# A change to a kernel

A Trainium2 kernel in raw Bass. Each change is traced through the code before it is run; then its result is given, and at the end why.

## The inputs

The reference program's inputs, by name, type and shape:

~~~text
L0_attn_x: float32 [2, 2048, 256]
L0_attn_Wq: float32 [256, 256]
L0_attn_bq: float32 [256]
L0_attn_Wk: float32 [256, 256]
L0_attn_Wv: float32 [256, 256]
L0_attn_bv: float32 [256]
L0_attn_Wo: float32 [256, 256]
L0_attn_bo: float32 [256]
L0_attn_lna_w: float32 [256]
L0_attn_lnc_w: float32 [16]
L0_attn_lnd_w: float32 [16]
L0_attn_Wlq: float32 [16, 16]
L0_attn_blq: float32 [16]
L0_attn_Wlk: float32 [16, 16]
L0_attn_blk: float32 [16]
L0_attn_Wlv: float32 [16, 16]
L0_attn_blv: float32 [16]
L0_attn_temp: float32 []
L0_attn_threshold: float32 []
L0_attn_factor: float32 []
L0_ffn_ln1_g: float32 [256]
L0_ffn_ln1_b: float32 [256]
L0_ffn_ln2_g: float32 [256]
L0_ffn_ln2_b: float32 [256]
L0_ffn_w_qkv: float32 [256, 768]
L0_ffn_w_o: float32 [256, 256]
L0_ffn_w_gate: float32 [256, 8]
L0_ffn_w1: float32 [8, 256, 1024]
L0_ffn_b1: float32 [8, 1024]
L0_ffn_w2: float32 [8, 1024, 256]
L0_ffn_b2: float32 [8, 256]
~~~

## The kernel

This version passes the check below. Parts that the changes do not touch are left out, as marked.

~~~python
# ... lines 1 to 9 stand in the diff
P = 128
B, T, D, H = 2, 2048, 256, 16
HD = D // H
HALVES = D // P
HG = P // HD
NG = B * HALVES
N = B * T
CH = 512
CPB = T // CH
NC = N // CH
TPC = CH // P
KT = T // P
ITERS = 3
TA = H
# ... lines 24 to 29 stand in the diff
QKS = HD ** -0.25
STACK = 6 * HD
ROWS = STACK + 3
Q_PARTS = (0, 0, 0, 1, 1, 2)
K_PARTS = (0, 1, 2, 0, 1, 0)
VW = 2 * HD
COLS = ["bq0", "bq1", "bv0", "bv1", "lna0", "lna1", "g1_0", "g1_1", "c1_0", "c1_1",
        "g2_0", "g2_1", "c2_0", "c2_1", "lnc", "lnd", "blq", "blk", "blv", "temp", "thr", "fac"]
COL = {n: i for i, n in enumerate(COLS)}
class Signal:
    def __init__(self, sem):
        self.sem, self.n = sem, 0
class Queues:
    ENGINES = ("tensor", "vector", "scalar", "gpsimd", "sync")
    def __init__(self, new_sem):
        self.q = {e: [] for e in self.ENGINES}
        self.seen = {e: {} for e in self.ENGINES}
# ... lines 47 to 54 stand in the diff
            if w is None:
                continue
            sig, v = w
            if self.seen[eng].get(sig, 0) < v:
# ... lines 59 to 67 stand in the diff
        return (sig, sig.n) if mark else None
    def dma_on(self, signal, dst, src, waits=()):
        need = self._waits("sync", waits)
# ... lines 71 to 85 stand in the diff
            if sem is not None:
                ins.then_inc(sem, by)
def build_program(nc, a, out):
    ctx = ExitStack()
    with ctx:
        def sem(name):
            return ctx.enter_context(nc.semaphore(name))
        Q = Queues(sem)
        def sb(stack, name, shape, dt=F32):
            return stack.enter_context(nc.sbuf_tensor(name, shape, dt))
        def dram(name, shape, dt=F32):
            return nc.dram_tensor(name, shape, dt, kind="Internal").ap()
        psum = ctx.enter_context(nc.psum_tensor("psum", [P, 8 * CH], F32))
        banks = [psum[:, i * CH:(i + 1) * CH] for i in range(8)]
        bank_free = [None] * 8
        o_ffn = dram("o_ffn", [NG, P, T])
        parts = [{k: dram(f"parts_{k}{i}", [3, P, T], BF16) for k in "qk"} for i in range(NG)]
        x1_d = dram("x1_d", [N, D])
        cst = sb(ctx, "cst", [P, 7 * P])
        ident, bmean, center, mask_s, mask_t, ones, same = (cst[:, i * P:(i + 1) * P] for i in range(7))
        cols = sb(ctx, "cols", [P, len(COLS)])
        ident_bf = sb(ctx, "ident_bf", [P, P], BF16)
        mask_s_bf = sb(ctx, "mask_s_bf", [P, P], BF16)
        mask_t_bf = sb(ctx, "mask_t_bf", [P, P], BF16)
        eps_col = sb(ctx, "eps_col", [P, 1])
        wlin = {k: sb(ctx, f"wl_{k}", [P, P]) for k in "qkv"}
        wnq = sb(ctx, "wnq", [P, ITERS])
        ts_tmp = sb(ctx, "ts_tmp", [P, 4])
        diff_cols = sb(ctx, "diff_cols", [P, 1])
        flag = sb(ctx, "flag", [P, 4])
        v_stack = ExitStack()
# ... lines 117 to 123 stand in the diff
        m_blocks = []
        m_zero = None
        for k in "qkv":
            m_zero = Q.op("vector", lambda e, k=k: e.memset(wlin[k][:, :], 0.0))
        blocks_in = Signal(sem("blocks_in"))
        for k in "qkv":
            for g in range(HG):
                s = slice(g * HD, (g + 1) * HD)
# ... lines 132 to 155 left out
        def norm4(st, src, dst, waits, free=()):
            m = None
            for j in range(TPC):
                m = Q.op("vector", lambda e, j=j: e.bn_stats(st[:, j, 0:6], src[:, j, :]), list(waits) + list(free),
                         mark=j == TPC - 1)
            mv = None
            for j in range(TPC):
                mv = Q.op("vector", lambda e, j=j: e.bn_aggr(st[:, j, 6:8], st[:, j, 0:6]), [m], mark=j == TPC - 1)
            s1 = Q.op("scalar", lambda e: e.activation(st[:, :, 8], st[:, :, 7], ACT.Ln, bias=eps_col[:, :]), [mv, m_eps])
            s2 = Q.op("scalar", lambda e: e.activation(st[:, :, 8], st[:, :, 8], ACT.Exp, scale=-0.5), [s1])
            for j in range(TPC):
                m = Q.op("vector", lambda e, j=j: e.tensor_scalar(dst[:, j, :], src[:, j, :], st[:, j, 6:7],
                                                                 st[:, j, 8:9], ALU.subtract, ALU.mult), [s2, mv],
                         mark=j == TPC - 1)
            return m
        def transpose4(src, dst, b0, scales, biases, waits, free):
            marks = []
            for h in range(HALVES):
                bk = b0 + h
                for j in range(TPC):
                    m = Q.op("tensor", lambda e, h=h, j=j, bk=bk: e.transpose(
                        banks[bk][:, j * P:(j + 1) * P], src[:, j, h * P:(h + 1) * P], ident),
                        list(waits) + [bank_free[bk], m_small], mark=j == TPC - 1)
                kw = {} if biases is None else {"bias": biases[h]}
                bank_free[bk] = Q.op("scalar", lambda e, h=h, bk=bk, kw=kw: e.activation(
# ... lines 181 to 187 stand in the diff
            w_in = {k: sb(st1, f"w{k}_sb", [P, HALVES, D]) for k in "qkvo"}
            wqkv = sb(st1, "wqkv", [P, HALVES, 3 * D])
            bo4 = sb(st1, "bo4", [P, TPC, D])
            y_first = sb(st1, "y_first", [TA, B, D])
            weights_in = Signal(sem("weights_in"))
            xs = sb(st1, "xs", [B * TA, D])
# ... lines 194 to 199 left out
            W = XB * TA
# ... lines 201 to 219 left out
            def first_attention():
# ... lines 221 to 247 left out
                for i, k in enumerate("qkv"):
                    for o in range(HALVES):
                        at = slice(i * W + o * B * TA, i * W + (o + 1) * B * TA)
# ... lines 251 to 306 left out
                    def bc(v):
                        return v[:, :].unsqueeze(2).to_broadcast([TA, XB * HG, TA])
# ... lines 309 to 452 left out
        def attention(bufs, heads, fillers, on_assembled, start):
            LEAD = 3
            AHEAD = KT + LEAD
            S_BANKS, T_BANKS, PV, MISC = ((0, 1), (2, 3)), (4, 5), 6, 7
# ... lines 457 to 464 left out
            def load_stack(n):
# ... lines 466 to 468 left out
                waits = [t_last.get(n - 3), s_last.get(n - 3)] + list(parts_stored[inst])
                for j in range(6):
                    rows = slice(hh * HD, (hh + 1) * HD)
                    dst = slice(j * HD, (j + 1) * HD)
                    Q.dma_on(sig, bufs["qst"][sl][dst, :], parts[inst]["q"][Q_PARTS[j], rows, :], waits)
                    stack_mark[n] = Q.dma_on(sig, bufs["kst"][sl][dst, :], parts[inst]["k"][K_PARTS[j], rows, :], waits)
# ... lines 475 to 544 left out
            def values(t):
                n, kt = t // KT, t % KT
                g, hh = heads[n]
                for r in range(CPB):
                    m0 = max(0, -((r - kt) // CPB))
                    if m0 >= KT // CPB:
                        continue
                    mov = bufs["p"][t % 3][:, :].rearrange("p (m r i) -> p r m i", r=CPB, i=P)[:, r, m0:, :]
                    m = Q.op("tensor", lambda e, r=r, m0=m0, mov=mov: e.matmul(
                        banks[PV][r * VW:(r + 1) * VW, m0 * P:CH], v_tok[:, g, kt, hh, :], mov,
                        start=kt == 0, stop=kt == KT - CPB + r),
                        [exp_mark[t], v_ready[g], bank_free[PV] if kt == 0 else None], mark=r == CPB - 1)
                pv_mark[t] = m
            def evacuate(n):
                inst, hh = heads[n]
                o = bufs["oev"][n % 2]
                bank_free[PV] = Q.op("scalar", lambda e: e.activation(o[:, :], banks[PV][:, :], ACT.Identity),
                                     [pv_mark[n * KT + KT - 1]] + list(oev_dma.get(n - 2, ())))
                marks = []
                rows = slice(hh * HD, (hh + 1) * HD)
                for r in range(CPB):
# ... lines 566 to 572 stand in the diff
            for t in range(-2 * KT, last_t + 1):
                if t % KT == 0 and 0 <= t // KT + 2 < n_heads:
                    load_stack(t // KT + 2)
                s = t + AHEAD
                todo = chunks(t % KT) if 0 <= t < last_t else []
                for c, off in todo[:2]:
# ... lines 579 to 599 left out
        bufs = {
            "stack_sig": [Signal(sem(f"stack_in{i}")) for i in range(3)],
            "nmax_sig": [Signal(sem(f"nmax_in{i}")) for i in range(3)],
# ... lines 603 to 617 left out
        assembled, asm_free, o_stored = {}, {}, {}
        def fin_stages(g):
# ... lines 620 to 622 left out
            for cc in range(CPB):
                at = slice(cc * CH, (cc + 1) * CH)
                for j in range(TPC):
                    def rec(cc=cc, j=j):
                        p = slice(cc * CH + j * P, cc * CH + (j + 1) * P)
                        Q.op("vector", lambda e: e.reciprocal(den[:, p], den[:, p]), assembled[g], mark=j == TPC - 1)
# ... lines 629 to 636 left out
        fillers = {}
        for g in range(NG):
            for i, f in enumerate(fin_stages(g)):
                fillers.setdefault(HG * KT * (g + 1) + 2 + i, []).append(f)
        attention(bufs, [(g, hh) for g in range(NG) for hh in range(HG)], fillers, assembled, mid_end)
        att2_end = [(s, s.n) for s in Q.done.values()] + [x for v in asm_free.values() for x in v]
# ... lines 643 to 677 stand in the diff
                for j in range(TPC):
# ... lines 679 to 709 stand in the diff
            for c in range(NC):
                if c + 1 < NC:
# ... lines 712 to 847 stand in the diff
    eye = np.eye(P, dtype=np.float32)
# ... lines 849 to 856 stand in the diff
    A = {k[len("L0_attn_"):]: np.asarray(v) for k, v in inputs.items() if k.startswith("L0_attn_")}
    G = {k[len("L0_ffn_"):]: np.asarray(v) for k, v in inputs.items() if k.startswith("L0_ffn_")}
    def halves(v):
        return [v[i * P:(i + 1) * P] for i in range(HALVES)]
    def per_head(v):
        return np.tile(v, HG)
    def everywhere(v):
        return np.broadcast_to(v, (P,))
    cols = np.stack(halves(A["bq"]) + halves(A["bv"]) + halves(A["lna_w"]) + halves(G["ln1_g"]) + halves(G["ln1_b"])
# ... lines 866 to 874 stand in the diff
        "w_qkv": G["w_qkv"], "w_o": G["w_o"], "w_gate": G["w_gate"], "w1": G["w1"], "w2": G["w2"], "b2": G["b2"],
        "b1": G["b1"].reshape(E_, FT, P).transpose(2, 0, 1).reshape(P, E_ * FT),
    }
    arrays = {f"in_{k}": np.ascontiguousarray(v) for k, v in arrays.items()}
    nc = _bacc.Bacc("TRN2", target_bir_lowering=False, num_devices=1)
    aps = {k[3:]: nc.dram_tensor(k, v.shape, mybir.dt.from_np(v.dtype), kind="ExternalInput").ap()
           for k, v in arrays.items()}
    res = nc.dram_tensor("out_0", (N, D), F32, kind="ExternalOutput").ap()
# ... lines 883 to 885 left out
~~~

## The check

Each version is built for the chip and then run in the instruction-level simulator with its race detector on. The run must end, and the outputs must be finite and agree with the reference within bounds. A version can fail by a data race, a semaphore race, a deadlock, NaN or inf, wrong values, a read of memory that it has not written, or a refusal by the build. The simulator fills memory that was never written with NaN and refuses most reads of bytes that still belong to an earlier tile.

## Change 1, to the kernel above

~~~diff
--- before.py
+++ after.py
@@ -1,9 +1,11 @@
-from contextlib import ExitStack
+from contextlib import ExitStack, contextmanager
 import numpy as np
 import concourse.bass as bass
 from concourse import mybir
 F32 = mybir.dt.float32
 BF16 = mybir.dt.bfloat16
+I32 = mybir.dt.int32
+U32 = mybir.dt.uint32
 ACT = mybir.ActivationFunctionType
 ALU = mybir.AluOpType
 AX_X = mybir.AxisListType.X
@@ -24,6 +26,8 @@
 XB = HALVES * B
 E_, F_ = 8, 1024
 FT = F_ // P
+BLK = 256
+BT = BLK // P
 EPS = 1e-5
 NEG = -3.0e38
 SM = 1.0 / float(np.sqrt(HD))
@@ -47,8 +51,8 @@
         self.new_sem = new_sem
         self.done = {}
         self.rings = {}
-    def phase(self, name):
-        self.done = {e: Signal(self.new_sem(f"{e}_done_{name}")) for e in self.ENGINES[:4]}
+    def phase(self, name, engines=ENGINES[:4]):
+        self.done = {e: Signal(self.new_sem(f"{e}_done_{name}")) for e in engines}
     def _waits(self, eng, waits):
         need = []
         for w in waits:
@@ -59,9 +63,9 @@
                 self.seen[eng][sig] = v
                 need.append((sig.sem, v))
         return need
-    def op(self, eng, build, waits=(), mark=True):
+    def op(self, eng, build, waits=(), mark=True, signal=None):
         need = self._waits(eng, waits)
-        sig = self.done[eng] if mark else None
+        sig = signal or self.done[eng] if mark else None
         if mark:
             sig.n += 1
         self.q[eng].append((need, build, sig.sem if mark else None, 1))
@@ -71,15 +75,53 @@
         signal.n += 16
         self.q["sync"].append((need, lambda e, d=dst, s=src: e.dma_start(d, s), signal.sem, 16))
         return (signal, signal.n)
-    def dma(self, ring, dst, src, waits=(), depth=8):
+    def dma(self, ring, dst, src, waits=(), depth=6):
         if ring not in self.rings:
             self.rings[ring] = ([Signal(self.new_sem(f"{ring}_{i}")) for i in range(depth)], [0])
         sigs, at = self.rings[ring]
         s = sigs[at[0] % len(sigs)]
         at[0] += 1
         return self.dma_on(s, dst, src, list(waits) + [(s, s.n)] * (s.n > 0))
-    def play(self, name, eng):
-        for need, build, sem, by in self.q[name]:
+    def gather(self, signal, out, table, index, waits=()):
+        need = self._waits("gpsimd", waits)
+        signal.n += 16
+        self.q["gpsimd"].append((need, lambda e, o=out, t=table, i=index: e.indirect_dma_start(
+            out=o, out_offset=None, in_=t, in_offset=bass.IndirectOffsetOnAxis(ap=i, axis=0)), signal.sem, 16))
+        return (signal, signal.n)
+    def scatter(self, signal, table, index, src, waits=()):
+        need = self._waits("gpsimd", waits)
+        signal.n += 16
+        self.q["gpsimd"].append((need, lambda e, s=src, t=table, i=index: e.indirect_dma_start(
+            out=t, out_offset=bass.IndirectOffsetOnAxis(ap=i, axis=0), in_=s, in_offset=None), signal.sem, 16))
+        return (signal, signal.n)
+    def wait(self, eng, mark):
+        self.q[eng].append(([(mark[0].sem, mark[1])], lambda e: None, None, 0))
+    def settle(self, eng, signal):
+        signal.n += 1
+        self.q[eng].append(([], lambda e: e.drain(), signal.sem, 1))
+        return (signal, signal.n)
+    @contextmanager
+    def more_than(self, expert, tokens):
+        outer, seen = self.q, self.seen
+        self.q = {e: [] for e in self.ENGINES}
+        self.seen = {e: dict(v) for e, v in seen.items()}
+        yield
+        inner, self.q, self.seen = self.q, outer, seen
+        for e in self.ENGINES:
+            if inner[e]:
+                self.q[e].append(("more_than", expert, tokens, inner[e]))
+    def play(self, name, eng, counts=None):
+        self._play(self.q[name], eng, counts, {})
+    def _play(self, items, eng, counts, loaded):
+        for item in items:
+            if item[0] == "count":
+                loaded[item[1]] = eng.value_load(counts[0:1, item[1]:item[1] + 1], min_val=0, max_val=N)
+                continue
+            if item[0] == "more_than":
+                with eng.If(loaded[item[1]] > item[2]):
+                    self._play(item[3], eng, counts, loaded)
+                continue
+            need, build, sem, by = item
             for s, v in need:
                 eng.wait_ge(s, v)
             ins = build(eng)
@@ -117,7 +159,7 @@
         v_tok = sb(v_stack, "v_tok", [P, NG, KT, HG, VW])
         def col(name):
             return cols[:, COL[name]:COL[name] + 1]
-        Q.phase("setup")
+        Q.phase("early")
         setup_in = Signal(sem("setup_in"))
         Q.dma_on(setup_in, cst[:, :], a["consts"])
         m_small = Q.dma_on(setup_in, cols[:, :], a["cols"])
@@ -181,7 +223,6 @@
                     dst[h], banks[bk][:, :], ACT.Identity, scale=scales[h], **kw), [m, m_small] + list(free))
                 marks.append(bank_free[bk])
             return marks[-1]
-        Q.phase("mid")
         parts_stored, v_ready = {}, {}
         ORDER = [c for c in range(NC) if c % CPB] + [c for c in range(NC) if c % CPB == 0]
         with ExitStack() as st1:
@@ -566,7 +607,7 @@
                     for buf, r0 in (("num", r * VW), ("den", r * VW + HD)):
                         dst = bufs[buf][inst % 2][rows, :].rearrange("p (m r i) -> p r m i", r=CPB, i=P)[:, r, :, :]
                         marks.append(Q.dma("assemble", dst, o[r0:r0 + HD, :].rearrange("p (m i) -> p m i", i=P),
-                                           [bank_free[PV]] + list(asm_free.get(inst - 2, ())), depth=16))
+                                           [bank_free[PV]] + list(asm_free.get(inst - 2, ())), depth=12))
                 oev_dma[n] = marks
                 on_assembled.setdefault(inst, []).extend(marks)
             last_t = n_heads * KT
@@ -643,35 +684,48 @@
         att.close()
         Q.phase("gate")
         v_stack.close()
+        NT = NC * TPC
+        xn_d = dram("xn_d", [N, D])
+        y_d = dram("y_d", [2 * N + P, D])
         acc = sb(ctx, "acc", [P, NC, TPC, D])
-        xfT = sb(ctx, "xfT", [P, HALVES, N])
-        gates = sb(ctx, "gates", [P, NC * TPC, E_])
-        b2_sb = sb(ctx, "b2_sb", [E_, D])
+        gate_w = sb(ctx, "gate_w", [P, NT, 2])
+        from_u = sb(ctx, "from_u", [P, E_ * NT], U32)
+        to_u = sb(ctx, "to_u", [P, E_ * NT], U32)
+        counts_i = sb(ctx, "counts_i", [P, E_], I32)
         b1_sb = sb(ctx, "b1_sb", [P, E_, FT])
-        x1_free = None
-        with ExitStack() as st4:
-            wo2 = sb(st4, "wo2", [P, HALVES, D])
-            wg = sb(st4, "wg", [P, HALVES, E_])
-            idx8 = sb(st4, "idx8", [P, NC * TPC, E_])
-            oin_g = [[sb(st4, f"of{r}{h}", [P, CH]) for h in range(HALVES)] for r in range(2)]
-            xr_g = [sb(st4, f"x1r{i}", [P, TPC, D]) for i in range(2)]
-            rs_ = [sb(st4, f"res{i}", [P, TPC, D]) for i in range(2)]
-            xno_g = [sb(st4, f"xfn{i}", [P, TPC, D]) for i in range(2)]
-            stt_g = [sb(st4, f"st4_{i}", [P, TPC, 9]) for i in range(2)]
-            w4_in = Signal(sem("w4_in"))
-            Q.dma_on(w4_in, wo2[:, :, :], a["w_o"].rearrange("(h p) o -> p h o", p=P), att2_end)
-            Q.dma_on(w4_in, wg[:, :, :], a["w_gate"].rearrange("(h p) o -> p h o", p=P))
-            Q.dma_on(w4_in, idx8[:, :, :], a["idx8"].rearrange("p (t e) -> p t e", e=E_))
-            Q.dma_on(w4_in, b2_sb[:, :], a["b2"])
-            m_w4 = Q.dma_on(w4_in, b1_sb[:, :, :], a["b1"].rearrange("p (e f) -> p e f", e=E_))
-            ld, xn_m, tr_m, mm_o, res_m, acc_m = {}, {}, {}, {}, {}, {}
+        w1s = [sb(ctx, f"w1s{i}", [P, HALVES, F_]) for i in range(2)]
+        w2s = [sb(ctx, f"w2s{i}", [P, FT, D]) for i in range(2)]
+        with ExitStack() as st3:
+            wo2 = sb(st3, "wo2", [P, HALVES, D])
+            wg = sb(st3, "wg", [P, HALVES, E_])
+            b2_sb = sb(st3, "b2_sb", [E_, D])
+            rc = sb(st3, "rc", [P, P + (E_ + 2) * NT + 2 * E_ + 1])
+            before = rc[:, 0:P]
+            iota = rc[:, P:P + E_ * NT]
+            row1 = rc[:, P + E_ * NT:P + (E_ + 2) * NT]
+            slot0 = rc[:, P + (E_ + 2) * NT:P + (E_ + 2) * NT + E_]
+            rank8 = rc[:, P + (E_ + 2) * NT + E_:P + (E_ + 2) * NT + 2 * E_]
+            spare1 = rc[:, P + (E_ + 2) * NT + 2 * E_:]
+            oin = [[sb(st3, f"of{r}{h}", [P, CH]) for h in range(HALVES)] for r in range(2)]
+            x1r = [sb(st3, f"x1r{i}", [P, TPC, D]) for i in range(2)]
+            res = [sb(st3, f"res{i}", [P, TPC, D]) for i in range(2)]
+            xno = [sb(st3, f"xno{i}", [P, TPC, D]) for i in range(2)]
+            xfT = [sb(st3, f"xfT{i}", [P, HALVES, CH]) for i in range(2)]
+            stg = [sb(st3, f"stg{i}", [P, TPC, 9]) for i in range(2)]
+            w3_in = Signal(sem("w3_in"))
+            Q.dma_on(w3_in, wo2[:, :, :], a["w_o"].rearrange("(h p) o -> p h o", p=P), att2_end)
+            Q.dma_on(w3_in, wg[:, :, :], a["w_gate"].rearrange("(h p) o -> p h o", p=P))
+            Q.dma_on(w3_in, rc[:, :], a["routes"])
+            Q.dma_on(w3_in, b2_sb[:, :], a["b2"])
+            m_w3 = Q.dma_on(w3_in, b1_sb[:, :, :], a["b1"].rearrange("p (e f) -> p e f", e=E_))
+            ld, xn_m, tr_m, mm_o, acc_m, st_xn, lg_ev, mm_lg = {}, {}, {}, {}, {}, {}, {}, {}
             def g_load(c):
                 b, cc, r = c // CPB, c % CPB, c % 2
                 at = slice(cc * CH, (cc + 1) * CH)
-                ms = [Q.dma("mid_in", oin_g[r][h][:, :], o_ffn[b * HALVES + h, :, at],
-                            [mm_o.get(c - 2), m_w4]) for h in range(HALVES)]
-                ms.append(Q.dma("mid_in", xr_g[r][:, :, :], x1_d[c * CH:(c + 1) * CH, :].rearrange("(j p) d -> p j d", p=P),
-                                [acc_m.get(c - 2), m_w4]))
+                ms = [Q.dma("mid_in", oin[r][h][:, :], o_ffn[b * HALVES + h, :, at],
+                            [mm_o.get(c - 2), m_w3]) for h in range(HALVES)]
+                ms.append(Q.dma("mid_in", x1r[r][:, :, :], x1_d[c * CH:(c + 1) * CH, :].rearrange("(j p) d -> p j d", p=P),
+                                [acc_m.get(c - 2), m_w3]))
                 ld[c] = ms
             def g_a(c):
                 r = c % 2
@@ -679,31 +733,121 @@
                     bk = j // 2
                     for h in range(HALVES):
                         m = Q.op("tensor", lambda e, j=j, h=h, bk=bk: e.matmul(
-                            banks[bk][:, (j % 2) * D:(j % 2 + 1) * D], oin_g[r][h][:, j * P:(j + 1) * P], wo2[:, h, :],
-                            start=h == 0, stop=h == 1), ld[c] + [m_w4, bank_free[bk]], mark=h == 1)
+                            banks[bk][:, (j % 2) * D:(j % 2 + 1) * D], oin[r][h][:, j * P:(j + 1) * P], wo2[:, h, :],
+                            start=h == 0, stop=h == 1), ld[c] + [m_w3, bank_free[bk]], mark=h == 1)
                     if j % 2 == 1:
                         m1 = Q.op("vector", lambda e, bk=bk, j=j: e.tensor_tensor(
-                            rs_[r][:, j - 1:j + 1, :], banks[bk][:, :].rearrange("p (j d) -> p j d", j=2),
-                            xr_g[r][:, j - 1:j + 1, :], ALU.add), [m, xn_m.get(c - 2), acc_m.get(c - 2)] + ld[c])
+                            res[r][:, j - 1:j + 1, :], banks[bk][:, :].rearrange("p (j d) -> p j d", j=2),
+                            x1r[r][:, j - 1:j + 1, :], ALU.add), [m, xn_m.get(c - 2), acc_m.get(c - 2)] + ld[c])
                         bank_free[bk] = m1
                 mm_o[c] = m
-                acc_m[c] = Q.op("gpsimd", lambda e: e.tensor_tensor(acc[:, c, :, :], rs_[r][:, :, :], xr_g[r][:, :, :],
+                acc_m[c] = Q.op("gpsimd", lambda e: e.tensor_tensor(acc[:, c, :, :], res[r][:, :, :], x1r[r][:, :, :],
                                                                    ALU.add), [m1])
-                xn_m[c] = norm4(stt_g[r], rs_[r], xno_g[r], [m1], [tr_m.get(c - 2)])
-            lg_m = None
+                xn_m[c] = norm4(stg[r], res[r], xno[r], [m1], [tr_m.get(c - 2), st_xn.get(c - 2)])
+                st_xn[c] = Q.dma("x1_out", xn_d[c * CH:(c + 1) * CH, :].rearrange("(j p) d -> p j d", p=P),
+                                 xno[r][:, :, :], [xn_m[c]])
+            B_LG, B_TABLE, B_GT, B_B2 = 4, 5, 6, 7
+            lg = [sb(st3, f"lg{i}", [P, TPC, E_]) for i in range(2)]
             def g_b(c):
                 r = c % 2
-                tr_m[c] = transpose4(xno_g[r], [xfT[:, h, c * CH:(c + 1) * CH] for h in range(HALVES)], 2,
-                                     [col("g2_0"), col("g2_1")], [col("c2_0"), col("c2_1")], [xn_m[c]], [])
-                bk = 4 + c % 2
+                tr_m[c] = transpose4(xno[r], [xfT[r][:, h, :] for h in range(HALVES)], 2,
+                                     [col("g2_0"), col("g2_1")], [col("c2_0"), col("c2_1")], [xn_m[c]], [mm_lg.get(c - 2)])
                 for j in range(TPC):
                     for h in range(HALVES):
-                        m = Q.op("tensor", lambda e, j=j, h=h, bk=bk: e.matmul(
-                            banks[bk][:, j * E_:(j + 1) * E_], xfT[:, h, c * CH + j * P:c * CH + (j + 1) * P], wg[:, h, :],
-                            start=h == 0, stop=h == 1), [tr_m[c], bank_free[bk]], mark=h == 1)
-                bank_free[bk] = Q.op("vector", lambda e: e.tensor_copy(
-                    gates[:, c * TPC:(c + 1) * TPC, :], banks[bk][:, 0:TPC * E_].rearrange("p (t e) -> p t e", e=E_)), [m])
-                return bank_free[bk]
+                        m = Q.op("tensor", lambda e, j=j, h=h: e.matmul(
+                            banks[B_LG][:, j * E_:(j + 1) * E_], xfT[r][:, h, j * P:(j + 1) * P], wg[:, h, :],
+                            start=h == 0, stop=h == 1), [tr_m[c], bank_free[B_LG]], mark=h == 1)
+                mm_lg[c] = m
+                bank_free[B_LG] = lg_ev[c] = Q.op("vector", lambda e: e.tensor_copy(
+                    lg[r][:, :, :], banks[B_LG][:, 0:TPC * E_].rearrange("p (t e) -> p t e", e=E_)), [m])
+            one = sb(st3, "g_one", [P, TPC])
+            t1, t2, hot1, hot2, sel, pos = (sb(st3, f"g_{n}", [P, TPC, E_]) for n in ("t1", "t2", "hot1", "hot2", "sel", "pos"))
+            base = sb(st3, "g_base", [P, E_])
+            slot_f = sb(st3, "g_slot_f", [P, TPC, 2])
+            slot_i, lo_i, hi_i = (sb(st3, f"g_{n}", [P, TPC, 2], I32) for n in ("slot_i", "lo_i", "hi_i"))
+            lo_f, hi_f = (sb(st3, f"g_{n}", [P, TPC, 2]) for n in ("lo_f", "hi_f"))
+            RING = 4
+            at_lo = [sb(st3, f"at_lo{i}", [P, P]) for i in range(RING)]
+            at_hi = [sb(st3, f"at_hi{i}", [P, E_ * NT]) for i in range(RING)]
+            gT = sb(st3, "gT", [E_, TPC, P])
+            put = {}
+            def bc(x):
+                return x.unsqueeze(2).to_broadcast([P, TPC, E_])
+            def dve(f, waits=()):
+                return Q.op("vector", f, [(Q.done["vector"], Q.done["vector"].n)] + list(waits))
+            def pick(src, w, hot):
+                dve(lambda e: e.tensor_reduce(w, src[:, :, :], AX_X, ALU.max))
+                dve(lambda e: e.tensor_tensor(hot[:, :, :], src[:, :, :], bc(w), ALU.is_equal))
+                dve(lambda e: e.tensor_tensor(hot[:, :, :], hot[:, :, :], rank4, ALU.mult))
+                dve(lambda e: e.tensor_reduce(one[:, :], hot[:, :, :], AX_X, ALU.max))
+                dve(lambda e: e.tensor_tensor(hot[:, :, :], rank4, bc(one[:, :]), ALU.is_equal))
+            rank4 = rank8.unsqueeze(1).to_broadcast([P, TPC, E_])
+            def g_route(c):
+                g = lg[c % 2]
+                if c == 0:
+                    dve(lambda e: e.tensor_copy(base[:, :], slot0), [m_w3])
+                dve(lambda e: e.tensor_reduce(one[:, :], g[:, :, :], AX_X, ALU.max), [lg_ev[c]])
+                m = dve(lambda e: e.tensor_tensor(g[:, :, :], g[:, :, :], bc(one[:, :]), ALU.subtract))
+                m = Q.op("scalar", lambda e: e.activation(g[:, :, :], g[:, :, :], ACT.Exp), [m])
+                dve(lambda e: e.tensor_reduce(one[:, :], g[:, :, :], AX_X, ALU.add), [m])
+                dve(lambda e: e.reciprocal(one[:, :], one[:, :]))
+                dve(lambda e: e.tensor_tensor(g[:, :, :], g[:, :, :], bc(one[:, :]), ALU.mult))
+                tiles = slice(c * TPC, (c + 1) * TPC)
+                w1_, w2_ = gate_w[:, tiles, 0], gate_w[:, tiles, 1]
+                pick(g, w1_, hot1)
+                dve(lambda e: e.scalar_tensor_tensor(t1[:, :, :], hot1[:, :, :], -2.0, g[:, :, :], ALU.mult, ALU.add))
+                pick(t1, w2_, hot2)
+                m_sel = dve(lambda e: e.tensor_tensor(sel[:, :, :], hot1[:, :, :], hot2[:, :, :], ALU.add))
+                s2 = sel[:, :, :].rearrange("p t e -> p (t e)")
+                w = TPC * E_
+                Q.op("tensor", lambda e: e.matmul(banks[B_LG][:, 2 * w:3 * w], before, s2, start=True, stop=True),
+                     [m_sel, bank_free[B_LG]], mark=False)
+                m_pre = Q.op("tensor", lambda e: e.matmul(banks[B_LG][:, 3 * w:4 * w], ones, s2, start=True, stop=True))
+                dve(lambda e: e.tensor_tensor(one[:, :], w1_, w2_, ALU.add))
+                dve(lambda e: e.reciprocal(one[:, :], one[:, :]))
+                dve(lambda e: e.tensor_tensor(w1_, w1_, one[:, :], ALU.mult))
+                dve(lambda e: e.tensor_tensor(w2_, w2_, one[:, :], ALU.mult))
+                dve(lambda e: e.tensor_tensor(t1[:, :, :], hot1[:, :, :], bc(w1_), ALU.mult))
+                dve(lambda e: e.tensor_tensor(t2[:, :, :], hot2[:, :, :], bc(w2_), ALU.mult))
+                m_g = dve(lambda e: e.tensor_tensor(t1[:, :, :], t1[:, :, :], t2[:, :, :], ALU.add))
+                for j in range(TPC):
+                    m = Q.op("tensor", lambda e, j=j: e.transpose(banks[B_GT][0:E_, j * P:(j + 1) * P], t1[:, j, :], ident),
+                             [m_g, bank_free[B_GT]], mark=j == TPC - 1)
+                bank_free[B_GT] = dve(lambda e: e.tensor_copy(
+                    gT[:, :, :], banks[B_GT][0:E_, :].rearrange("p (t i) -> p t i", t=TPC)), [m])
+                for j in range(TPC):
+                    m = Q.op("tensor", lambda e, j=j: e.matmul(banks[B_B2][:, (j % 2) * D:(j % 2 + 1) * D], gT[:, j, :],
+                                                              b2_sb[:, :], start=True, stop=True),
+                             [bank_free[B_GT], bank_free[B_B2]], mark=j % 2 == 1)
+                    if j % 2 == 1:
+                        bank_free[B_B2] = dve(lambda e, j=j: e.tensor_tensor(
+                            acc[:, c, j - 1:j + 1, :], acc[:, c, j - 1:j + 1, :],
+                            banks[B_B2][:, :].rearrange("p (j d) -> p j d", j=2), ALU.add), [m, acc_m[c]])
+                for j in range(TPC):
+                    dve(lambda e, j=j: e.tensor_tensor(pos[:, j, :], banks[B_LG][:, 2 * w + j * E_:2 * w + (j + 1) * E_],
+                                                       base[:, :], ALU.add), [m_pre])
+                    bank_free[B_LG] = dve(lambda e, j=j: e.tensor_tensor(
+                        base[:, :], banks[B_LG][:, 3 * w + j * E_:3 * w + (j + 1) * E_], base[:, :], ALU.add))
+                for k, hot in ((0, hot1), (1, hot2)):
+                    dve(lambda e, hot=hot: e.tensor_tensor(t2[:, :, :], hot[:, :, :], pos[:, :, :], ALU.mult))
+                    dve(lambda e, k=k: e.tensor_reduce(slot_f[:, :, k], t2[:, :, :], AX_X, ALU.add))
+                dve(lambda e: e.tensor_copy(slot_i[:, :, :], slot_f[:, :, :]))
+                dve(lambda e: e.tensor_scalar(lo_i[:, :, :], slot_i[:, :, :], P - 1, None, ALU.bitwise_and))
+                dve(lambda e: e.tensor_scalar(hi_i[:, :, :], slot_i[:, :, :], 7, None, ALU.logical_shift_right))
+                dve(lambda e: e.tensor_copy(lo_f[:, :, :], lo_i[:, :, :]))
+                m_lh = dve(lambda e: e.tensor_copy(hi_f[:, :, :], hi_i[:, :, :]))
+                for j in range(TPC):
+                    for k in range(2):
+                        n = (c * TPC + j) * 2 + k
+                        r = n % RING
+                        Q.op("vector", lambda e, j=j, k=k, r=r: e.tensor_scalar(
+                            at_lo[r][:, :], iota[:, 0:P], lo_f[:, j, k:k + 1], None, ALU.is_equal),
+                            [m_lh, put.get(n - RING)], mark=False)
+                        m = Q.op("vector", lambda e, j=j, k=k, r=r, t=c * TPC + j: e.tensor_scalar(
+                            at_hi[r][:, :], iota, hi_f[:, j, k:k + 1], row1[:, 2 * t + k:2 * t + k + 1], ALU.is_equal, ALU.mult))
+                        put[n] = Q.op("tensor", lambda e, n=n, r=r: e.matmul(
+                            banks[B_TABLE][:, 0:E_ * NT], at_lo[r][:, :], at_hi[r][:, :], start=n == 0,
+                            stop=n == 2 * NT - 1), [m, bank_free[B_TABLE] if n == 0 else None])
             g_load(0)
             g_load(1)
             g_a(0)
@@ -712,136 +856,163 @@
                     g_a(c + 1)
                 if c + 2 < NC:
                     g_load(c + 2)
-                lg_m = g_b(c)
-            NT = NC * TPC
-            one = sb(st4, "g_one", [P, NT])
-            t1, t2, hot1, hot2 = (sb(st4, f"g_{n}", [P, NT, E_]) for n in ("t1", "t2", "hot1", "hot2"))
-            w1_, w2_ = sb(st4, "g_w1", [P, NT]), sb(st4, "g_w2", [P, NT])
-            def bc(x):
-                return x[:, :].unsqueeze(2).to_broadcast([P, NT, E_])
-            def dve(f, waits=()):
-                return Q.op("vector", f, [(Q.done["vector"], Q.done["vector"].n)] + list(waits))
-            dve(lambda e: e.tensor_reduce(one[:, :], gates[:, :, :], AX_X, ALU.max))
-            m = dve(lambda e: e.tensor_tensor(gates[:, :, :], gates[:, :, :], bc(one), ALU.subtract))
-            m = Q.op("scalar", lambda e: e.activation(gates[:, :, :], gates[:, :, :], ACT.Exp), [m])
-            dve(lambda e: e.tensor_reduce(one[:, :], gates[:, :, :], AX_X, ALU.add), [m])
-            dve(lambda e: e.reciprocal(one[:, :], one[:, :]))
-            dve(lambda e: e.tensor_tensor(gates[:, :, :], gates[:, :, :], bc(one), ALU.mult))
-            def pick(src, w, hot):
-                dve(lambda e: e.tensor_reduce(w[:, :], src[:, :, :], AX_X, ALU.max))
-                dve(lambda e: e.tensor_tensor(hot[:, :, :], src[:, :, :], bc(w), ALU.is_equal))
-                dve(lambda e: e.tensor_tensor(hot[:, :, :], hot[:, :, :], idx8[:, :, :], ALU.mult))
-                dve(lambda e: e.tensor_reduce(one[:, :], hot[:, :, :], AX_X, ALU.max))
-                dve(lambda e: e.tensor_tensor(hot[:, :, :], idx8[:, :, :], bc(one), ALU.is_equal))
-            pick(gates, w1_, hot1)
-            dve(lambda e: e.scalar_tensor_tensor(t1[:, :, :], hot1[:, :, :], -2.0, gates[:, :, :], ALU.mult, ALU.add))
-            pick(t1, w2_, hot2)
-            dve(lambda e: e.tensor_tensor(one[:, :], w1_[:, :], w2_[:, :], ALU.add))
-            dve(lambda e: e.reciprocal(one[:, :], one[:, :]))
-            dve(lambda e: e.tensor_tensor(w1_[:, :], w1_[:, :], one[:, :], ALU.mult))
-            dve(lambda e: e.tensor_tensor(w2_[:, :], w2_[:, :], one[:, :], ALU.mult))
-            dve(lambda e: e.tensor_tensor(t1[:, :, :], hot1[:, :, :], bc(w1_), ALU.mult))
-            dve(lambda e: e.tensor_tensor(t2[:, :, :], hot2[:, :, :], bc(w2_), ALU.mult))
-            m_gates = dve(lambda e: e.tensor_tensor(gates[:, :, :], t1[:, :, :], t2[:, :, :], ALU.add))
-            gate_end = [(s, s.n) for s in Q.done.values()]
-        Q.phase("moe")
-        w1s = [sb(ctx, f"w1s{i}", [P, HALVES, F_]) for i in range(2)]
-        w2s = [sb(ctx, f"w2s{i}", [P, FT, D]) for i in range(2)]
-        he = [sb(ctx, f"he{i}", [P, FT, CH]) for i in range(2)]
-        gT = [sb(ctx, f"gT{i}", [E_, P]) for i in range(2)]
+                g_b(c)
+                if c >= 1:
+                    g_route(c - 1)
+            g_route(NC - 1)
+            table, empty, to_f = at_hi[:3]
+            bank_free[B_TABLE] = dve(lambda e: e.tensor_copy(table[:, :], banks[B_TABLE][:, 0:E_ * NT]), [put[2 * NT - 1]])
+            dve(lambda e: e.tensor_scalar(empty[:, :], table[:, :], 0.0, None, ALU.is_equal))
+            dve(lambda e: e.scalar_tensor_tensor(to_f[:, :], empty[:, :], spare1, table[:, :], ALU.mult, ALU.add))
+            dve(lambda e: e.tensor_scalar(to_u[:, :], to_f[:, :], -1.0, None, ALU.add))
+            dve(lambda e: e.tensor_tensor(table[:, :], table[:, :], empty[:, :], ALU.add))
+            dve(lambda e: e.tensor_scalar(from_u[:, :], table[:, :], -1.0, None, ALU.add))
+            dve(lambda e: e.tensor_scalar(from_u[:, :], from_u[:, :], 1, None, ALU.logical_shift_right))
+            m_counts = dve(lambda e: e.tensor_tensor(counts_i[:, :], base[:, :], slot0, ALU.subtract))
+            gate_end = [(s, s.n) for s in Q.done.values()] + [st_xn[NC - 1], st_xn[NC - 2]] + list(st_xn.values())
+        T_BANK, H_BANKS, Y_BANKS = 0, (1, 2, 3, 4), (5, 6)
+        xg = [[sb(ctx, f"xg{i}{k}", [P, BT, D]) for k in range(2)] for i in range(2)]
+        xgT = sb(ctx, "xgT", [P, HALVES, BLK])
+        he = sb(ctx, "he", [P, FT, BLK])
+        yb = [[sb(ctx, f"yb{i}{k}", [P, BT, D]) for k in range(2)] for i in range(2)]
+        w_sig = [Signal(sem(f"expert_in{i}")) for i in range(2)]
+        settled = {e: Signal(sem(f"settled_{e}")) for e in ("tensor", "vector", "gpsimd")}
+        w_mark = {}
+        def load_expert(e_, waits):
+            i = e_ % 2
+            Q.dma_on(w_sig[i], w1s[i][:, :, :], a["w1"][e_].rearrange("(h p) f -> p h f", p=P), waits)
+            w_mark[e_] = Q.dma_on(w_sig[i], w2s[i][:, :, :], a["w2"][e_].rearrange("(f p) d -> p f d", p=P), waits)
+        load_expert(0, gate_end)
+        load_expert(1, gate_end)
+        for e in Q.ENGINES:
+            Q.q[e].append((Q._waits(e, gate_end), lambda g: None, None, 0))
+            for e_ in range(E_):
+                Q.q[e].append(("count", e_))
+        rows, turned, got = {}, {}, {}
+        def fetch(e_, j):
+            pe_before = (settled["tensor"], e_ - 1) if e_ >= 2 else None
+            for t in range(BT):
+                colm = e_ * NT + j * BT + t
+                rows[e_, j] = Q.gather(got[e_][j % 2], xg[e_ % 2][j % 2][:, t, :], xn_d, from_u[:, colm:colm + 1],
+                                       [turned.get((e_, j - 2)), pe_before])
+        def fetch_first(e_):
+            got[e_] = [Signal(sem(f"rows{e_}_{k}")) for k in range(2)]
+            with Q.more_than(e_, 0):
+                fetch(e_, 0)
+        def expert(e_):
+            par = e_ % 2
+            Q.phase(f"expert{e_}", ("tensor", "vector", "scalar"))
+            turn_sig = Signal(sem(f"turned{e_}"))
+            out_sig = Signal(sem(f"y_out{e_}"))
+            y_before = (settled["vector"], e_) if e_ >= 1 else None
+            out_before = (settled["gpsimd"], e_) if e_ >= 1 else None
+            xT_m, he_m, y_ev, stored = {}, {}, {}, {}
+            def turn(j):
+                for h in range(HALVES):
+                    for t in range(BT):
+                        m = Q.op("tensor", lambda e, h=h, t=t: e.transpose(
+                            banks[T_BANK][:, (h * BT + t) * P:(h * BT + t + 1) * P], xg[par][j % 2][:, t, h * P:(h + 1) * P],
+                            ident), [rows[e_, j], xT_m.get(j - 1)], mark=h == 1 and t == BT - 1, signal=turn_sig)
+                turned[e_, j] = m
+                for h in range(HALVES):
+                    xT_m[j] = Q.op("scalar", lambda e, h=h: e.activation(
+                        xgT[:, h, :], banks[T_BANK][:, h * BLK:(h + 1) * BLK], ACT.Identity, scale=col(f"g2_{h}"),
+                        bias=col(f"c2_{h}")), [m])
+            def hidden(j):
+                for pair in range(FT // 2):
+                    bk = H_BANKS[pair]
+                    for f in (2 * pair, 2 * pair + 1):
+                        at = slice((f % 2) * BLK, (f % 2 + 1) * BLK)
+                        for h in range(HALVES):
+                            m = Q.op("tensor", lambda e, f=f, h=h, bk=bk, at=at: e.matmul(
+                                banks[bk][:, at], w1s[par][:, h, f * P:(f + 1) * P], xgT[:, h, :],
+                                start=h == 0, stop=h == 1), [xT_m[j], w_mark[e_]], mark=h == 1 and f % 2 == 1)
+                    for f in (2 * pair, 2 * pair + 1):
+                        at = slice((f % 2) * BLK, (f % 2 + 1) * BLK)
+                        he_m[j, f] = Q.op("scalar", lambda e, f=f, bk=bk, at=at: e.activation(
+                            he[:, f, :], banks[bk][:, at], ACT.Gelu_apprx_tanh, bias=b1_sb[:, e_, f:f + 1]), [m])
+            def down(j):
+                for t in range(BT):
+                    bk = Y_BANKS[t]
+                    for f in range(FT):
+                        m = Q.op("tensor", lambda e, f=f, t=t, bk=bk: e.matmul(
+                            banks[bk][:, 0:D], he[:, f, t * P:(t + 1) * P], w2s[par][:, f, :],
+                            start=f == 0, stop=f == FT - 1), [he_m[j, f], y_ev.get((j - 1, t)), y_before],
+                            mark=f == FT - 1)
+                    y_ev[j, t] = Q.op("vector", lambda e, t=t, bk=bk: e.tensor_copy(
+                        yb[par][j % 2][:, t, :], banks[bk][:, 0:D]), [m, stored.get(j - 2, out_before)])
+                for t in range(BT):
+                    colm = e_ * NT + j * BT + t
+                    stored[j] = Q.scatter(out_sig, y_d, to_u[:, colm:colm + 1], yb[par][j % 2][:, t, :],
+                                          [y_ev[j, t], (out_sig, out_sig.n), out_before])
+            def block(j):
+                hidden(j)
+                more = j + 1 < N // BLK
+                if more:
+                    with Q.more_than(e_, (j + 1) * BLK):
+                        fetch(e_, j + 1)
+                        turn(j + 1)
+                down(j)
+                last_store = stored[j]
+                if more:
+                    with Q.more_than(e_, (j + 1) * BLK):
+                        block(j + 1)
+                Q.wait("gpsimd", last_store)
+            if e_ + 1 < E_:
+                fetch_first(e_ + 1)
+            with Q.more_than(e_, 0):
+                turn(0)
+                block(0)
+            for eng, signal in settled.items():
+                Q.settle(eng, signal)
+            if e_ + 2 < E_:
+                load_expert(e_ + 2, [(settled["tensor"], e_ + 1)])
+        fetch_first(0)
+        for e_ in range(E_):
+            expert(e_)
+        Q.phase("final", ("vector", "scalar"))
+        yg = [sb(ctx, f"yg{i}", [P, TPC, 2, D]) for i in range(2)]
         fst = [sb(ctx, f"fst{i}", [P, TPC, 9]) for i in range(2)]
         fin = [sb(ctx, f"fin{i}", [P, TPC, D]) for i in range(2)]
-        w_sig = [Signal(sem(f"expert_in{i}")) for i in range(2)]
-        last_y, last_h = {}, {}
-        w_mark = {}
-        def load_expert(e_):
-            i = e_ % 2
-            w = [last_y.get(e_ - 2), last_h.get(e_ - 2)] + gate_end
-            Q.dma_on(w_sig[i], w1s[i][:, :, :], a["w1"][e_].rearrange("(h p) f -> p h f", p=P), w)
-            w_mark[e_] = Q.dma_on(w_sig[i], w2s[i][:, :, :], a["w2"][e_].rearrange("(f p) d -> p f d", p=P), w)
-        h_at, y_at = [0], [0]
-        he_m, y_m = {}, {}
-        acc_last = {}
-        load_expert(0)
-        load_expert(1)
-        for i in range(NC * TPC):
-            c, j, r = i // TPC, i % TPC, i % 2
-            bk = 4 + i % 2
-            m = Q.op("tensor", lambda e, i=i, bk=bk: e.transpose(banks[bk][0:E_, 0:P], gates[:, i, :], ident),
-                     [m_gates, bank_free[bk]] + gate_end)
-            m = Q.op("vector", lambda e, r=r, bk=bk: e.tensor_copy(gT[r][:, :], banks[bk][0:E_, 0:P]),
-                     [m, acc_last.get(("g", i - 2))])
-            bank_free[bk] = m
-            bk2 = 6 + i % 2
-            m = Q.op("tensor", lambda e, r=r, bk2=bk2: e.matmul(banks[bk2][:, 0:D], gT[r][:, :], b2_sb[:, :], start=True,
-                                                               stop=True), [m, bank_free[bk2]])
-            acc_last["g", i] = m
-            acc_last[i] = bank_free[bk2] = Q.op("vector", lambda e, c=c, j=j, bk2=bk2: e.tensor_tensor(
-                acc[:, c, j, :], acc[:, c, j, :], banks[bk2][:, 0:D], ALU.add), [m])
-        def hidden(e_, c):
-            s = e_ * NC + c
-            for f in range(FT):
-                bk = h_at[0] % 4
-                h_at[0] += 1
-                for h in range(HALVES):
-                    m = Q.op("tensor", lambda e, f=f, h=h, bk=bk: e.matmul(
-                        banks[bk][:, :], w1s[e_ % 2][:, h, f * P:(f + 1) * P], xfT[:, h, c * CH:(c + 1) * CH],
-                        start=h == 0, stop=h == 1), [w_mark[e_], bank_free[bk]], mark=h == 1)
-                bank_free[bk] = Q.op("scalar", lambda e, f=f, bk=bk: e.activation(
-                    he[s % 2][:, f, :], banks[bk][:, :], ACT.Gelu_apprx_tanh, bias=b1_sb[:, e_, f:f + 1]),
-                    [m, y_m.get(s - 2)])
-                he_m[s, f] = bank_free[bk]
-            last_h[e_] = m
-        def down(e_, c):
-            s = e_ * NC + c
+        used, fin_st, yg_m = {}, {}, {}
+        def load_rows(c):
+            yg_m[c] = Q.dma("mid_in", yg[c % 2][:, :, :, :], y_d[2 * c * CH:2 * (c + 1) * CH, :].rearrange(
+                "(j p k) d -> p j k d", p=P, k=2), [used.get(c - 2), (settled["gpsimd"], E_)])
+        load_rows(0)
+        load_rows(1)
+        for c in range(NC):
             for j in range(TPC):
-                bk = 4 + y_at[0] % 4
-                y_at[0] += 1
-                for f in range(FT):
-                    m = Q.op("tensor", lambda e, f=f, j=j, bk=bk: e.matmul(
-                        banks[bk][:, 0:D], he[s % 2][:, f, j * P:(j + 1) * P], w2s[e_ % 2][:, f, :],
-                        start=f == 0, stop=f == FT - 1), [he_m[s, f], bank_free[bk]], mark=f == FT - 1)
-                t = c * TPC + j
-                acc_last[t] = bank_free[bk] = Q.op("vector", lambda e, t=t, j=j, bk=bk: e.scalar_tensor_tensor(
-                    acc[:, c, j, :], banks[bk][:, 0:D], gates[:, t, e_:e_ + 1], acc[:, c, j, :], ALU.mult, ALU.add),
-                    [m, acc_last[t]])
-            y_m[s] = last_y[e_] = m
-        fin_st = {}
-        def finish(c):
+                for k in range(2):
+                    m = Q.op("vector", lambda e, c=c, j=j, k=k: e.scalar_tensor_tensor(
+                        acc[:, c, j, :], yg[c % 2][:, j, k, :], gate_w[:, c * TPC + j, k:k + 1], acc[:, c, j, :],
+                        ALU.mult, ALU.add), [yg_m[c], m if k else None])
+            used[c] = m
+            if c + 2 < NC:
+                load_rows(c + 2)
             r = c % 2
-            m = norm4(fst[r], acc[:, c, :, :], fin[r], [acc_last[c * TPC + j] for j in range(TPC)], [fin_st.get(c - 2)])
-            fin_st[c] = Q.dma("final_out", out[c * CH:(c + 1) * CH, :].rearrange("(j p) d -> p j d", p=P),
+            m = norm4(fst[r], acc[:, c, :, :], fin[r], [used[c]], [fin_st.get(c - 2)])
+            fin_st[c] = Q.dma("x1_out", out[c * CH:(c + 1) * CH, :].rearrange("(j p) d -> p j d", p=P),
                               fin[r][:, :, :], [m])
-        seq = [(e_, c) for e_ in range(E_) for c in range(NC)]
-        hidden(*seq[0])
-        for i, (e_, c) in enumerate(seq):
-            if i + 1 < len(seq):
-                hidden(*seq[i + 1])
-            down(e_, c)
-            if c == NC - 1 and e_ + 2 < E_:
-                load_expert(e_ + 2)
-        for c in range(NC):
-            finish(c)
         all_dma = [s for sigs, _ in Q.rings.values() for s in sigs if s.n]
         final_waits = [(s.sem, s.n) for s in all_dma]
         block = ctx.enter_context(nc.Block())
         @block.sync
         def _(eng):
-            Q.play("sync", eng)
+            Q.play("sync", eng, counts_i)
             for s, v in final_waits:
                 eng.wait_ge(s, v)
         @block.tensor
         def _(eng):
-            Q.play("tensor", eng)
+            Q.play("tensor", eng, counts_i)
         @block.vector
         def _(eng):
-            Q.play("vector", eng)
+            Q.play("vector", eng, counts_i)
         @block.scalar
         def _(eng):
-            Q.play("scalar", eng)
+            Q.play("scalar", eng, counts_i)
         @block.gpsimd
         def _(eng):
-            Q.play("gpsimd", eng)
+            Q.play("gpsimd", eng, counts_i)
 def shape_constants():
     p = np.arange(P)
     same = (p[:, None] // HD == p[None, :] // HD).astype(np.float32)
@@ -849,8 +1020,12 @@
     later = np.float32(NEG)
     mask_s = np.where(p[None, :] > p[:, None], later, np.float32(0))
     consts = np.concatenate([eye, same / HD, eye - same / HD, mask_s, mask_s.T, np.ones((P, P), np.float32), same], 1)
-    idx8 = np.broadcast_to(np.arange(E_, 0, -1, dtype=np.float32), (P, N // P, E_)).reshape(P, -1)
-    return np.ascontiguousarray(consts.astype(np.float32)), np.ascontiguousarray(idx8)
+    nt = N // P
+    row1 = 1 + 2 * (p[:, None, None] + P * np.arange(nt)[None, :, None]) + np.arange(2)[None, None, :]
+    rows = [np.broadcast_to(r, (P, len(r))) for r in (np.arange(E_ * nt), np.arange(E_) * N, np.arange(E_, 0, -1))]
+    routes = np.concatenate([p[:, None] < p[None, :], rows[0], row1.reshape(P, 2 * nt), rows[1], rows[2],
+                             1 + 2 * N + p[:, None]], 1)
+    return np.ascontiguousarray(consts.astype(np.float32)), np.ascontiguousarray(routes.astype(np.float32))
 def kernel(**inputs):
     import concourse.bacc as _bacc
     from concourse.bass_utils import run_bass_kernel_spmd as _run
@@ -866,9 +1041,9 @@
                     + halves(G["ln2_g"]) + halves(G["ln2_b"])
                     + [per_head(A["lnc_w"]), per_head(A["lnd_w"]), per_head(A["blq"]), per_head(A["blk"]), per_head(A["blv"]),
                        everywhere(A["temp"]), everywhere(A["threshold"]), everywhere(A["factor"])], axis=1)
-    consts, idx8 = shape_constants()
+    consts, routes = shape_constants()
     arrays = {
-        "x": A["x"].reshape(N, D), "consts": consts, "idx8": idx8, "cols": cols,
+        "x": A["x"].reshape(N, D), "consts": consts, "routes": routes, "cols": cols,
         "WqT": A["Wq"].T, "WkT": A["Wk"].T, "WvT": A["Wv"].T, "WoT": A["Wo"].T,
         "WlqT": A["Wlq"].T, "WlkT": A["Wlk"].T, "WlvT": A["Wlv"].T,
         "bo4": np.tile(A["bo"], (P, TPC)),
~~~

### Trace

1. Hunks in order.
- Head: `contextmanager`, `I32`, `U32`, `BLK = 256`, `BT = 2`.
- `Queues`: `phase` takes an engine list, `op` takes a `signal`, and ring depth goes 8 to 6. New are `gather`, `scatter`, `wait`, `settle`, `more_than` and `_play`.
- Setup: phase "early"; phase "mid" goes. The "assemble" ring goes 16 to 12.
- Gate: per-chunk routing, tables `from_u`, `to_u`, `counts_i`, DRAM `xn_d`, `y_d`, banks 0 to 7.
- Experts: conditional blocks over gathered rows, banks 0 to 6. The final section reads `y_d` back.
- Play and host: `counts_i` reaches every engine, and `routes` replaces `idx8`.

2. `sig = signal or self.done[eng] if mark else None` parses as `(signal or done) if mark else None`. The default `engines=ENGINES[:4]` is evaluated in the class body, where the name exists. In `_play`, ordinary items begin with a list, so neither string test matches. Wait-only items carry `sem` None, so `then_inc` is not called on None.

3. Without phase "mid", the early signals count on. Marks hold signal and value, so old waits stay valid and later end lists cover more. Shorter rings only wait sooner, on `[(s, s.n)]`. Visible new semaphores are 16 `rows`, 8 `turned`, 8 `y_out`, 24 expert phase signals and a few others, about 60. Cuts in the rings and phases offset part; the total is not printed, but the listed ones stay below the 256 on the core, of which some are reserved.

4. Routes table. The width is 128 + 10·32 + 16 + 1 = 465. The host concatenates 128 + 256 + 64 + 8 + 8 + 1 = 465 in the order of the slices. `before[k, m] = k < m` gives an exclusive prefix. Slots reach at most 8·4096 − 1 = 32767, so `hi` is 0 to 255 and `lo` 0 to 127, matching `iota`.

5. Does the table invert? `row1` is 1 + 2·token + k. A filled cell gives `to_u` = 2·token + k and `from_u` = that shifted by one, the token. An empty cell gives `to_u` = 2N + p and `from_u` = 0. `y_d` has 2N + P rows, so all are in range. Spare rows differ per partition, so no scatter repeats an index, which the Trainium skill's DMA page warns about.

6. Gate banks. `g_a` uses 0 and 1, `transpose4` 2 and 3, logits and prefix 4, table 5, `gT` 6, b2 7. Could another start clear the table sum? Bank 5 gets only the 64 table matmuls, start at n = 0 and stop at 63. The PSUM page of the Trainium skill limits clearing to the written bank, so the sum survives.

7. Bank 4, c = 1: `g_b(1)` writes columns 0:32, and vector copies them to `lg[1]`. Then `g_route(0)` writes 64:128 after `bank_free[B_LG]`, and the last base add frees the bank. `g_b(2)` waits for that add, so its copy into `lg[0]` also follows every read of `lg[0]` in `g_route(0)`. The scalar Exp sits between marked waits.

8. Rings `at_lo`, `at_hi`: n = 0 to 3 fill, n = 4 waits `put[0]`, n = 63 uses slot 3. The unmarked `at_lo` write precedes the marked `at_hi` write on VectorE, which the Trainium skill calls strict FIFO. `table, empty, to_f = at_hi[:3]` reuses slots after `put[63]`, and PE matmuls complete in order, so slots 0 to 2 are idle.

9. Chunk buffers. `xno` is rewritten behind `tr_m` and `st_xn` of c − 2; `xfT` behind `mm_lg`; `res` and `x1r` behind `acc_m`. The b2 add waits `acc_m[c]`. `gate_end` carries all `st_xn` marks, so gathers follow the `xn_d` stores. All engines queue `gate_end` before any count load, and buffers allocated over `st3` come after it.

10. Conditional counts. If a region is skipped, does a later outside wait expect its increments? `turn(j+1)` on PE uses `turn_sig`, so `down(j)` keeps its `done["tensor"]` values. Scalar increments of `turn(j+1)` come after `he_m[j, f]`, and no scalar work outside the region follows in that expert. `got` and `out_sig` are per expert, and `seen` is restored after each region. The next expert has fresh signals, except `settled`, which increments unconditionally.

11. Expert 0, j = 0: two gathers raise `got[0][0]` to 32; PE waits 32, transposes 512 columns in bank 0, and scalar writes `xgT`. Hidden fills banks 1 to 4, down writes 5 and 6. For j = 1, the transposes follow hidden(0) in PE order, so `xgT` is free when `turn_sig` fires. Hidden(1) follows down(0), which waited all eight `he_m`, so banks 1 to 4 are evacuated. Gather j = 2 waits `turned[0, 0]` and raises the semaphore to 64.

12. Across experts. Gather for e ≥ 2 waits `settled["tensor"]` ≥ e − 1, after expert e − 2. `y_before` needs vector settled e. `out_before` needs gpsimd settled e, and the drain is preceded by `Q.wait("gpsimd", last_store)`. Each scatter waits for the former one through `(out_sig, out_sig.n)`, so spare rows do not race. The increments sit on drains, which the PSUM page accepts as a barrier.

13. Could that lock up? GpSimd queues `fetch_first(e+1)` before expert e's scatters; it waits for PE to finish e − 1. PE e − 1 needs vector e − 1, which needs scatters queued earlier on GpSimd. No cycle. Weights for e + 2 wait for tensor settled e + 1, on sync. A load of an expert with no tokens would have no waiting reader; that depends on data.

14. `y_d` read: every token has one slot in each of `hot1`, `hot2`, and each expert runs ceil(count/256) blocks. So rows 0 to 2N − 1 are written before `(settled["gpsimd"], E_)`. The final k = 1 multiply-add waits m of k = 0. The output uses ring "x1_out", which `final_waits` covers.

15. Late binding. New lambdas use function arguments or defaults. The gate now binds `oin`, `x1r`, `res`, `xno` in `build_program` where the former code used `oin_g`, `xr_g`, `rs_`, `xno_g`. A lambda in the omitted middle section reading the same names would see the new buffers at play time. Those lines are left out, so nothing can be concluded.

16. Space: gate persistents are about 68 KiB and `st3` about 60 KiB; the expert and final buffers come to about 51 KiB after `st3` closes. That is far from the limit. Operands: GpSimd touches no PSUM, integer operations run on integer tiles, and VectorE takes one PSUM input at most.

17. No printed line yields a fault. The riskiest access is the conditional gather into `xg`, closed by `[turned.get((e_, j - 2)), pe_before]`; the riskiest count is the skipped turn, closed by `signal=turn_sig`. The remaining doubt is the hidden names and builder rules for nested conditions. The forecast is a pass.

Verdict before the run: it passes the check (chance of passing: 70 in 100).

### Result

The version passed the check.

## Why change 1 passed

A near version was refused by the build:

~~~text
AssertionError: tensor_scalar: the bit-vector op pair op0=logical_shift_right, op1=bypass needs in0 and out of the same dtype, got in0 dt.int32 and out dt.uint32 (the compiler back end: "TSP bitVec op cannot do cast, so input/output dtype must match")
  line 1009, in _: Q.play("vector", eng, counts_i)
  line 114, in play: self._play(self.q[name], eng, counts, {})
  line 127, in _play: ins = build(eng)
  line 870, in <lambda>: dve(lambda e: e.tensor_scalar(from_u[:, :], from_i[:, :], 1, None, ALU.logical_shift_right))
~~~

From that version to this one:

~~~diff
--- before.py
+++ after.py
@@ -861,5 +861,5 @@
                     g_route(c - 1)
             g_route(NC - 1)
-            table, empty, to_f, from_i = at_hi[0], at_hi[1], at_hi[2], sb(st3, "from_i", [P, E_ * NT], I32)
+            table, empty, to_f = at_hi[:3]
             bank_free[B_TABLE] = dve(lambda e: e.tensor_copy(table[:, :], banks[B_TABLE][:, 0:E_ * NT]), [put[2 * NT - 1]])
             dve(lambda e: e.tensor_scalar(empty[:, :], table[:, :], 0.0, None, ALU.is_equal))
@@ -867,6 +867,6 @@
             dve(lambda e: e.tensor_scalar(to_u[:, :], to_f[:, :], -1.0, None, ALU.add))
             dve(lambda e: e.tensor_tensor(table[:, :], table[:, :], empty[:, :], ALU.add))
-            dve(lambda e: e.tensor_scalar(from_i[:, :], table[:, :], -1.0, None, ALU.add))
-            dve(lambda e: e.tensor_scalar(from_u[:, :], from_i[:, :], 1, None, ALU.logical_shift_right))
+            dve(lambda e: e.tensor_scalar(from_u[:, :], table[:, :], -1.0, None, ALU.add))
+            dve(lambda e: e.tensor_scalar(from_u[:, :], from_u[:, :], 1, None, ALU.logical_shift_right))
             m_counts = dve(lambda e: e.tensor_tensor(counts_i[:, :], base[:, :], slot0, ALU.subtract))
             gate_end = [(s, s.n) for s in Q.done.values()] + [st_xn[NC - 1], st_xn[NC - 2]] + list(st_xn.values())
~~~

The build could most easily have refused the index arithmetic that halves `2·token + k` into a token row. The kernel first writes `from_u` (allocated `U32`) with an arithmetic `tensor_scalar(from_u[:, :], table[:, :], -1.0, None, ALU.add)`, whose float input may be cast. It then shifts in place: `tensor_scalar(from_u[:, :], from_u[:, :], 1, None, ALU.logical_shift_right)`. Input and output are both uint32.

The near version put the difference into `from_i`, an `I32` tile, and shifted it into `from_u`. The builder stopped there: the bit-vector pair "needs in0 and out of the same dtype, got in0 dt.int32 and out dt.uint32". Of the three lines that differ, two are that pair and the third drops the allocation of `from_i`. The rule comes from the message, which quotes the compiler back end. It agrees with the raw-bit mode described on the Trainium skill's DVE operands page, where stream converters pass raw bits.

The other bit operations keep the rule: `lo_i` and `hi_i` are `I32`, read from the `I32` tile `slot_i`. The value is also safe as unsigned: an empty cell gives 0 + 1 − 1 = 0, and the largest cell gives 8192 − 1 = 8191, shifted to 4095, the last row of `xn_d`.

On a chip. No chip run of this version is shown, and a pass in the simulator leaves that open.

The trace in hindsight. Step 16 came nearest: "integer operations run on integer tiles". That is true, but the near version's `from_i` and `from_u` satisfy it too, so the deciding test, equal input and output dtype, was not made. Step 5 checked the shifted values only.

Step 16 also misadds. "`st3` about 60 KiB" is about 54 KiB, and "gate persistents are about 68 KiB" is about 66.5 KiB, and "about 51 KiB" for the expert and final buffers is about 50.3 KiB; the conclusion stands. The widths, banks and semaphore values in steps 4 to 14 recount correctly.

Step 15 rested on left-out lines; the pass settles in the simulator that the reused names did no harm. Step 3's semaphore total was partly unseen; the build accepted it. Step 13's case of an expert without tokens stays open: not run with a printed count of zero. Step 10 names `settled` as the only signal that experts share, but `w_sig` is shared too; its loads are queued outside the regions, so the counts still hold.

To carry over. When a change adds bitwise or shift `tensor_scalar` instructions, compare the dtypes of input and output tile for each: signed and unsigned 32-bit are different there, and any cast must sit in a separate instruction, such as an arithmetic one or a `tensor_copy`.
